# Three fused linear layers with LoRA adapters, quantised weights and expert gating

A Trainium2 kernel in raw Bass, and a series of changes to it. Each change is traced through the code, then its result is given.

The sync queue streams the 35 weight tiles of `TILES` through four `raw` slots; Pool adds the identity where needed, the scalar engine rounds each tile to a float32r high part, and the vector engine or Pool subtracts to get the low part. Each `product` call on PE is three matmuls (high by high, high by low, low by high) into PSUM. `run_chunk` multiplies the stacked matrix in `e_hi` and `e_lo` by `w1` and then by the quantised `w0`, and each chunk is evacuated back into the same buffers. Between the splits, numbered beats quantise `w0` block by block (blocks of 128 rows, called columns below) in seven levels on Pool, the scalar engine and the vector engine. A loop over four token groups then uses the merged weights, and counted semaphores order every step between the engines.

## The inputs

The reference program's inputs, by name, type and shape:

~~~text
x: float32 [8, 256, 1024]
condB_codebook: float32 [8]
itok_B_0_7: int32 [8]
itok_B_0_23: int32 [8]
itok_B_0_15: int32 [8]
L0_cond_weight: float32 [1024, 1024]
L0_cond_scale_log: float32 [1024, 8, 1]
L0_cond_lora_A: float32 [64, 1024]
L0_cond_lora_B: float32 [1024, 64]
L1_cond_W: float32 [1024, 1024]
L1_cond_Wr: float32 [8, 1024]
L1_cond_A: float32 [8, 16, 1024]
L1_cond_B: float32 [8, 1024, 16]
L2_cond_W: float32 [1024, 1024]
L2_cond_b: float32 [1024]
L2_cond_lora_As: float32 [32, 1024, 16]
L2_cond_lora_Bs: float32 [32, 16, 1024]
L3_cond_weight: float32 [16, 1024, 1024]
~~~

## The kernel

This version passes the check below. Parts that the changes do not touch are left out, as marked.

~~~python
from contextlib import ExitStack
import concourse.bass as bass
from concourse import mybir
F32 = mybir.dt.float32
F32R = mybir.dt.float32r
I32 = mybir.dt.int32
ALU = mybir.AluOpType
ACT = mybir.ActivationFunctionType
AX_X = mybir.AxisListType.X
P = 128
D = 1024
KT = D // P
NB = 8
TB = 256
TG = 512
G = NB * TB // TG
NE = 8
R1 = 16
ER = NE * R1
R0 = 64
R2 = 16
NL = 8
U0 = D
UE = U0 + NB * R2
A0 = UE + R2
UO = A0 + ER + NE
EW = UO + R2
TW = ER + NE + R2
S1W = (UE - 0) // 3
S2W = 436
assert 3 * S1W == UE and 3 * S2W >= UO and 3 * S2W <= EW and S1W + P <= 512
RAW = 4
TILES = [("bcat", 0)]
for _k in range(KT):
    TILES += [("w2", _k), ("w1", _k)]
TILES += [("as", 0), ("a", 0)]
TILES += [("w1", KT + _k) for _k in range(2 * KT)]
LEVELS = NL - 1
BEATS = KT * LEVELS
def phase1_plan():
    plan, beat = [], 0
    def beats(n):
        nonlocal beat
        out = [("beat", b) for b in range(beat, min(beat + n, BEATS + LEVELS + 1))]
        beat += len(out)
        return out
    for n, (kind, t) in enumerate(TILES):
        if kind == "w1" and t % KT == 1 and t > KT:
            plan += [("evac", t // KT - 1)]
        plan += [("split", n)]
        if kind == "w1":
            plan += beats(1 if t < KT else 2)
    plan += beats(4) + [("evac", 2)]
    plan += beats(BEATS + LEVELS + 1)
    return plan + [("evac", q) for q in (3, 4, 5)]
def chunk(q):
    return (0, q * S1W, S1W) if q < 3 else (1, (q - 3) * S2W, S2W)
def build(nc, x, cb, lang, id2, id3, w0, scale_log, lora_a, lora_bt, w1, wrt, at, bcat,
          w2t, b, las, lbs, w3t, y):
    plan = phase1_plan()
    with ExitStack() as ctx:
        def sb(name, shape, dt):
            return ctx.enter_context(nc.sbuf_tensor(name, shape, dt))
        def sem(name):
            return ctx.enter_context(nc.semaphore(name))
        e_hi = sb("e_hi", [P, KT, EW], F32R)
        e_lo = sb("e_lo", [P, KT, EW], F32R)
        with ExitStack() as early:
            w0_n = early.enter_context(nc.sbuf_tensor("w0_n", [P, KT, D], F32))
            w0_delta = early.enter_context(nc.sbuf_tensor("w0_delta", [P, KT, D], F32))
        w0_hi = sb("w0_hi", [P, KT, D], F32R)
        w0_lo = sb("w0_lo", [P, KT, D], F32R)
        ring_hi = sb("ring_hi", [P, 4, 512], F32R)
        ring_lo = sb("ring_lo", [P, 4, 512], F32R)
# ... lines 75 to 105 left out
        ps = ctx.enter_context(nc.psum_tensor("ps", [P, 8, 512], F32))
# ... lines 107 to 152 left out
        w3_hi = sem("w3_hi")
        w3_lo = sem("w3_lo")
        ring_free = sem("ring_free")
        now_ready = sem("now_ready")
        bs_hi1 = sem("bs_hi1")
        bs_done = sem("bs_done")
        t_done = sem("t_done")
        gate = sem("gate")
# ... lines 161 to 175 left out
        y_out = [sem(f"y_out{i}") for i in range(4)]
        block = ctx.enter_context(nc.Block())
        def raw_use(n):
            return n % RAW, 16 * (n // RAW + 1)
        as_n = TILES.index(("as", 0))
        def as_extra(n):
            return 16 * (NB - 1) if n >= as_n and n % RAW == as_n % RAW else 0
        def hi_count(n):
            return n + 1 + (n > TILES.index(("a", 0)))
        def diag_count(n):
            return sum(TILES[i][0] in ("w1", "w2") for i in range(n + 1))
        def by_pool(n):
            return TILES[n][0] == "w1" and TILES[n][1] % 2 == 1
        def lo_of(n):
            return (lo_pool if by_pool(n) else lo_done), sum(by_pool(i) == by_pool(n) for i in range(n + 1))
        stack_b, stack_a, stack_al = br_hi[:, 0:D], br_lo[:, 0:D], e_lo[:, KT - 1, 0:D]
        SET_RSCL, SET_END = 1, 23
        Y_BANKS = [[3, 4, 5, 6], [0, 2, 1, 7]]
        X_CREDIT, W3_CREDIT, BS_CREDIT, Y_CREDIT = 2, 2 * RAW, 2, 16
        GATE_STEPS, GATE_DV = 21, 14
        @block.sync
        def _(sp):
            sp.dma_start(ids_sb[0:1, 0, :], id2.rearrange("(o n) -> o n", o=1)).then_inc(s_ids, 16)
            sp.dma_start(ids_sb[0:1, 1, :], id3.rearrange("(o n) -> o n", o=1)).then_inc(s_ids, 16)
            def small(dst, src):
                sp.dma_start(dst, src).then_inc(s_small, 16)
            def load_raw(n):
                kind, t = TILES[n]
                slot, _ = raw_use(n)
                if n >= RAW:
                    sp.wait_ge(*lo_of(n - RAW))
                k = t % KT
                if kind == "as":
                    for i in range(NB):
                        a = sp.value_load(ids_sb[0:1, 0, i:i + 1], min_val=0, max_val=las.shape[0] - 1)
                        sp.dma_start(raw[:, slot, i * P:(i + 1) * P],
                                     las[bass.ds(a, 1)].rearrange("a p c -> p (a c)")).then_inc(s_raw[slot], 16)
                else:
                    src = {"bcat": bcat, "a": at}.get(kind)
                    if src is None:
                        src = (w1 if kind == "w1" else w2t)[k * P:(k + 1) * P, :]
                    sp.dma_start(raw[:, slot, :], src).then_inc(s_raw[slot], 16)
            def load_w0(t):
                sp.dma_start(w0_n[:, t, :], w0[t * P:(t + 1) * P, :]).then_inc(s_w0t[t], 16)
            for half in (slice(0, R0), slice(R0, P)):
                sp.dma_start(xraw[half, 0, :], lora_bt).then_inc(s_lora, 16)
                sp.dma_start(xraw[half, 1, :], lora_a).then_inc(s_lora, 16)
# ... lines 223 to 237 left out
            def load_x(g, i):
                sp.wait_ge(x_lo_done, 4 * g + i + 1)
                sp.dma_start(xraw[:, i % 2, :], x[bass.ds(g, 1), :, i * D:(i + 1) * D]
                             .rearrange("g p c -> p (g c)")).then_inc(s_x[i % 2], 16)
            def load_w3(g, j, k):
                slot = k % RAW
                a = sp.value_load(ids_sb[0:1, 1, bass.ds(2 * g + j, 1)], min_val=0,
                                  max_val=w3t.shape[0] - 1)
                sp.wait_ge(w3_lo, 2 * (16 * g + 8 * j + k + 1))
                sp.dma_start(raw[:, slot, :], w3t[bass.ds(a, 1), k * P:(k + 1) * P, :]
                             .rearrange("a p c -> p (a c)")).then_inc(s_w3[slot], 16)
            def load_bs(g):
                for j in range(2):
                    a = sp.value_load(ids_sb[0:1, 0, bass.ds(2 * g + j, 1)], min_val=0,
                                      max_val=lbs.shape[0] - 1)
                    sp.wait_ge(bs_done, 2 * (g + 1))
                    for c in range(3):
                        sp.dma_start(bs_raw[32 * c + R2 * j:32 * c + R2 * (j + 1), :],
                                     lbs[bass.ds(a, 1)].rearrange("a r c -> (a r) c")).then_inc(s_bs, 16)
            def group(g, last):
                load_bs(g)
                for k in range(KT):
                    load_w3(g, 0, k)
                if not last:
                    for i in range(4):
                        load_x(g + 1, i)
                for k in range(KT):
                    load_w3(g, 1, k)
            for i in range(4):
                load_x(0, i)
            with sp.Fori(0, G - 1) as g:
                group(g, False)
            group(G - 1, True)
        @block.gpsimd
        def _(pool):
            pool.memset(ident[:, :], 0.0).then_inc(s_ident, 1)
            pool.iota(iota_i[:, :], pattern=[[1, NE]], base=0, channel_multiplier=0).then_inc(s_iota, 1)
            pool.wait_ge(s_ident, 1)
            pool.affine_select(out=ident[:, :], in_=ident[:, :], compare_op=ALU.not_equal, fill=1.0, base=0,
                               pattern=[[-1, P]], channel_multiplier=1).then_inc(s_ident, 1)
            pool.memset(e_hi[:, :, UE:A0].bitcast(F32), 0.0).then_inc(s_zero, 1)
            pool.memset(e_lo[:, :, UE:A0].bitcast(F32), 0.0).then_inc(s_zero, 1)
            pool.memset(e_hi[:, :, UO:EW].bitcast(F32), 0.0).then_inc(s_zero, 1)
            pool.memset(e_lo[:, :, UO:EW].bitcast(F32), 0.0).then_inc(s_zero, 1)
            pool.memset(h2_tok[:, :, :], 0.0).then_inc(s_zero, 1)
            pool.wait_ge(s_ident, 2)
            def add_identity(n):
                kind, t = TILES[n]
                slot, landed = raw_use(n)
                d = raw[:, slot, (t % KT) * P:(t % KT + 1) * P]
                pool.wait_ge(s_raw[slot], landed + as_extra(n))
                pool.tensor_tensor(d, d, ident[:, :], ALU.add).then_inc(diag_done, 1)
            def split_lo(n):
                t = TILES[n][1]
                sl = slice(2 * (t % 2), 2 * (t % 2) + 2)
                pool.wait_ge(hi_done, hi_count(n))
                pool.tensor_tensor(ring_lo[:, sl, :], raw[:, n % RAW, :].rearrange("p (h c) -> p h c", h=2),
                                   ring_hi[:, sl, :].bitcast(F32), ALU.subtract).then_inc(lo_pool, 1)
            def make_n(j):
                if j == 0:
                    pool.wait_ge(s_set, SET_RSCL)
                pool.wait_ge(s_w0t[j], 16)
                pool.wait_ge(delta_out, 2 * (j + 1))
                pool.tensor_tensor(w0_n[:, j, :], w0_n[:, j, :], w0_delta[:, j, :], ALU.add).then_inc(n_done, 1)
                pool.wait_ge(n_done, 2 * j + 1)
                v = w0_n[:, j, :].rearrange("p (g c) -> p g c", g=NE)
                pool.tensor_tensor(v, v, rscl[:, j, :].unsqueeze(2).to_broadcast([P, NE, P]),
                                   ALU.mult).then_inc(n_done, 1)
            def ste(j):
                for h in range(2):
                    a, nn = lvl[j % 2][:, h, :], w0_n[:, j, h * 512:(h + 1) * 512]
                    pool.wait_ge(q_add, 14 * j + 12 + h + 1)
                    pool.tensor_tensor(a, a, nn, ALU.subtract).then_inc(q_ste, 1)
                    pool.wait_ge(q_ste, 4 * j + 2 * h + 1)
                    pool.tensor_tensor(a, a, nn, ALU.add).then_inc(q_ste, 1)
            def w0_identity(j):
                h, c = j * P // 512, j * P % 512
                d = acc[j % 2][:, h, c:c + P]
                pool.wait_ge(q_scaled, 2 * (j + 1))
                pool.tensor_tensor(d, d, ident[:, :], ALU.add).then_inc(q_diag, 1)
            make_n(0)
            for kind, n in plan:
                if kind == "split" and TILES[n][0] in ("w1", "w2"):
                    add_identity(n)
                    if by_pool(n):
                        split_lo(n)
                if kind == "beat":
                    j, level = divmod(n, LEVELS)
                    if level == 0 and 0 < j <= KT:
                        ste(j - 1)
                    if level == 1 and j + 1 < KT:
                        make_n(j + 1)
                    if level == 5 and j > 0:
                        w0_identity(j - 1)
            def now(g):
                pool.wait_ge(h2_mm, g)
                for j, at_col in ((0, UE), (1, UO)):
                    cols = bass.ds(U0 + R2 * j + 2 * R2 * g, R2)
                    pool.tensor_copy(e_hi[:, :, at_col:at_col + R2], e_hi[:, :, cols]).then_inc(now_ready, 1)
                    pool.tensor_copy(e_lo[:, :, at_col:at_col + R2], e_lo[:, :, cols]).then_inc(now_ready, 1)
                    pool.tensor_copy(br_now_hi[:, j, :], br_hi[:, cols]).then_inc(now_ready, 1)
                    pool.tensor_copy(br_now_lo[:, j, :], br_lo[:, cols]).then_inc(now_ready, 1)
            def w3_identity(g, j, k):
                slot = k % RAW
                d = raw[:, slot, k * P:(k + 1) * P]
                pool.wait_ge(s_w3[slot], 16 * (4 * g + 2 * j + k // RAW + 1))
                pool.tensor_tensor(d, d, ident[:, :], ALU.add).then_inc(w3_diag, 1)
            def group(g, last):
                for j in range(2):
                    for k in range(KT):
                        w3_identity(g, j, k)
                        if j == 0 and k == 5 and not last:
                            now(g + 1)
            pool.wait_ge(ev_lo, 6 * KT)
            now(0)
            with pool.Fori(0, G - 1) as g:
                group(g, False)
            group(G - 1, True)
        @block.scalar
        def _(act):
# ... lines 358 to 362 left out
            for i in range(2 * KT):
                j, h = divmod(i, 2)
                act.wait_ge(delta_mm, i + 1)
                act.activation(w0_delta[:, j, h * 512:(h + 1) * 512], ps[:, i % 8, :], ACT.Copy,
                               scale=0.5).then_inc(delta_out, 1)
            def split_hi(n):
                kind, t = TILES[n]
                slot, landed = raw_use(n)
                src = raw[:, slot, :]
                act.wait_ge(s_raw[slot], landed + as_extra(n))
                if kind in ("w1", "w2"):
                    act.wait_ge(diag_done, diag_count(n))
                if kind == "w1":
                    if t >= 2:
                        q_old, k_old = divmod(t - 2, KT)
                        if k_old == KT - 1:
                            act.wait_ge(bank_done, KT * (q_old + 1))
                        else:
                            act.wait_ge(w1_used, (KT - 1) * q_old + k_old + 1)
                    dst = ring_hi[:, 2 * (t % 2):2 * (t % 2) + 2, :]
                    src = src.rearrange("p (h c) -> p h c", h=2)
                elif kind == "w2":
                    dst = e_hi[:, t, 0:D]
                elif kind == "bcat":
                    dst = bc_hi[:, :]
                elif kind == "as":
                    dst = e_hi[:, :, U0:UE].rearrange("p k (b r) -> p k b r", b=NB)
                    src = src.rearrange("p (b k r) -> p k b r", b=NB, k=KT)
                elif kind == "a":
                    dst = e_hi[:, :, A0:A0 + ER]
                    src = src.rearrange("p (k c) -> p k c", k=KT)
                act.activation(dst, src, ACT.Copy).then_inc(hi_done, 1)
                if kind == "a":
                    act.activation(e_hi[:, :, A0 + ER:UO], wr_raw[:, :, :], ACT.Copy).then_inc(hi_done, 1)
            def beat(b):
                j, level = divmod(b, LEVELS)
                if j < KT:
                    for h in range(2):
                        if level > 0:
                            act.wait_ge(q_acc, 14 * j + 2 * (level - 1) + h + 1)
                            act.activation(lvl[j % 2][:, h, :], acc[j % 2][:, h, :], ACT.Identity,
                                           bias=dif[:, LEVELS - 1 - level:LEVELS - level]).then_inc(q_add, 1)
                if level == 0 and 0 < j <= KT:
                    for h in range(2):
                        act.wait_ge(q_acc, 14 * (j - 1) + 2 * (LEVELS - 1) + h + 1)
                        act.activation(lvl[(j - 1) % 2][:, h, :], acc[(j - 1) % 2][:, h, :], ACT.Identity,
                                       bias=cbt[:, 1, 0:1]).then_inc(q_add, 1)
                if level == 6 and j > 0:
                    act.wait_ge(q_diag, j)
                    act.activation(w0_hi[:, j - 1, :].rearrange("p (h c) -> p h c", h=2),
                                   acc[(j - 1) % 2][:, :, :], ACT.Copy).then_inc(q_hi, 1)
            def evac(q):
                step, c0, w = chunk(q)
                for m in range(KT):
                    act.wait_ge(bank_done, KT * q + m + 1)
                    ins = act.activation(e_hi[:, m, c0:c0 + w], ps[:, m, 0:w], ACT.Copy)
                    if step == 0 and m < 3:
                        ins.then_inc(ev_hi, 1)
                        ins = act.activation(br_hi[:, c0 + m * P:c0 + (m + 1) * P], ps[:, m, w:w + P], ACT.Copy)
                    ins.then_inc(ev_hi, 1)
            act.wait_ge(s_set, SET_END)
            for kind, n in plan:
                if kind == "split":
                    split_hi(n)
                elif kind == "beat":
                    beat(n)
                else:
                    evac(n)
            def split_x(g, i):
                act.wait_ge(s_x[i % 2], 16 * (2 * g + i // 2 + 1))
                act.activation(x_hi[:, 2 * i:2 * i + 2, :], xraw[:, i % 2, :].rearrange("p (c t) -> p c t", c=2),
                               ACT.Copy).then_inc(x_hi_done, 1)
            def split_w3(g, j, k):
                act.wait_ge(w3_diag, 16 * g + 8 * j + k + 1)
                for h in range(2):
                    old = 2 * k + h - 4
                    done = (2 * KT - 2) * (2 * g + j)
                    if old >= 0:
                        act.wait_ge(ring_free, done + (2 * KT - 2) + old + 1)
                    elif old < -2:
                        act.wait_ge(ring_free, done + (2 * KT - 2) + old + 3)
                    else:
                        act.wait_ge(y_mm, 4 * (2 * g + j) + 2 * (old + 3))
                    act.activation(ring_hi[:, (2 * k + h) % 4, :], raw[:, k % RAW, h * 512:(h + 1) * 512],
                                   ACT.Copy).then_inc(w3_hi, 1)
            def y_evac(g, j):
                for i in range(4):
                    n = 8 * g + 4 * j + i
                    h, t = divmod(i, 2)
                    act.wait_ge(y_mm, 4 + n + 1)
                    act.wait_ge(y_out[i], Y_CREDIT + 16 * (2 * g + j))
                    act.activation(tmp[:, i, :], ps[:, Y_BANKS[j][2 * t + h], :], ACT.Copy).then_inc(y_free, 1)
                    act.wait_ge(y_free, KT + n + 1)
                    act.dma_start(y[bass.ds(4 * g + 2 * j + t, 1), :, h * 512:(h + 1) * 512]
                                  .rearrange("t p c -> p (t c)"), tmp[:, i, :]).then_inc(y_out[i], 16)
# ... lines 458 to 504 left out
        def _(dve):
            steps = [0]
            def link(ins):
                steps[0] += 1
                ins.then_inc(s_set, 1)
                dve.wait_ge(s_set, steps[0])
            def minus(out, whole, hi):
                return dve.tensor_tensor(out, whole, hi.bitcast(F32), ALU.subtract)
            dve.memset(stack_al[R0:P, :].bitcast(F32), 0.0).then_inc(lora_lo, 1)
            dve.wait_ge(lora_hi, 1)
            minus(stack_b[R0:P, :], xraw[R0:P, 0, :], stack_b[R0:P, :]).then_inc(lora_lo, 1)
            dve.wait_ge(lora_hi, 2)
            minus(stack_al[0:R0, :], xraw[0:R0, 1, :], stack_a[0:R0, :]).then_inc(lora_lo, 1)
            dve.wait_ge(s_exp, 1)
            link(dve.reciprocal(rscl[:, :, :], scl[:, :, :]))
# ... lines 520 to 528 left out
            def s(i):
                return thr[:, i:i + 1]
            def tt(i):
                return cbt[:, 3, i:i + 1]
# ... lines 533 to 549 left out
            def split_lo(n):
                kind, t = TILES[n]
                slot, _ = raw_use(n)
                src = raw[:, slot, :]
                dve.wait_ge(hi_done, hi_count(n))
                if kind == "w1":
                    a, b_ = ring_lo, ring_hi
                    sl = slice(2 * (t % 2), 2 * (t % 2) + 2)
                    ins = minus(a[:, sl, :], src.rearrange("p (h c) -> p h c", h=2), b_[:, sl, :])
                elif kind == "w2":
                    if t == KT - 1:
                        dve.wait_ge(delta_mm, 2 * KT)
                    ins = minus(e_lo[:, t, 0:D], src, e_hi[:, t, 0:D])
                elif kind == "bcat":
                    ins = minus(bc_lo[:, :], src, bc_hi[:, :])
                elif kind == "as":
                    ins = minus(e_lo[:, :, U0:UE].rearrange("p k (b r) -> p k b r", b=NB),
                                src.rearrange("p (b k r) -> p k b r", b=NB, k=KT),
                                e_hi[:, :, U0:UE].rearrange("p k (b r) -> p k b r", b=NB))
                elif kind == "a":
                    ins = minus(e_lo[:, :, A0:A0 + ER], src.rearrange("p (k c) -> p k c", k=KT),
                                e_hi[:, :, A0:A0 + ER])
                ins.then_inc(lo_done, 1)
                if kind == "a":
                    dve.wait_ge(hi_done, hi_count(n) + 1)
                    minus(e_lo[:, :, A0 + ER:UO], wr_raw[:, :, :], e_hi[:, :, A0 + ER:UO]).then_inc(s_zero, 1)
            def beat(b):
                j, level = divmod(b, LEVELS)
                if level == 0 and j > 1:
                    p = j - 2
                    dve.wait_ge(q_hi, p + 1)
                    v = w0_hi[:, p, :].rearrange("p (h c) -> p h c", h=2)
                    minus(w0_lo[:, p, :].rearrange("p (h c) -> p h c", h=2), acc[p % 2][:, :, :],
                          v).then_inc(q_lo, 1)
                if j < KT:
                    for h in range(2):
                        nn = w0_n[:, j, h * 512:(h + 1) * 512]
                        a, l = acc[j % 2][:, h, :], lvl[j % 2][:, h, :]
                        k = LEVELS - 1 - level
                        if level == 0:
                            dve.wait_ge(n_done, 2 * (j + 1))
                            if j >= 2:
                                dve.wait_ge(q_lo, j - 1)
                            ins = dve.tensor_scalar(a, nn, s(k), dif[:, k:k + 1], ALU.is_gt, ALU.mult)
                        else:
                            dve.wait_ge(q_add, 14 * j + 2 * (level - 1) + h + 1)
                            ins = dve.scalar_tensor_tensor(out=a, in0=nn, scalar=s(k), in1=l,
                                                           op0=ALU.is_gt, op1=ALU.mult)
                        ins.then_inc(q_acc, 1)
                if level == 4 and 0 < j <= KT:
                    p = j - 1
                    for h in range(2):
                        dve.wait_ge(q_ste, 4 * p + 2 * (h + 1))
                        for c in range(4):
                            cols = slice(c * P, (c + 1) * P)
                            ins = dve.scalar_tensor_tensor(
                                out=acc[p % 2][:, h, cols], in0=lvl[p % 2][:, h, cols],
                                scalar=scl[:, p, 4 * h + c:4 * h + c + 1],
                                in1=w0_delta[:, p, h * 512 + c * P:h * 512 + (c + 1) * P],
                                op0=ALU.mult, op1=ALU.add)
                        ins.then_inc(q_scaled, 1)
            def evac(q):
                step, c0, w = chunk(q)
                for m in range(KT):
                    extra = 3 if step else min(m, 3)
                    base = (KT + 3) * min(q, 3) + KT * max(q - 3, 0)
                    brs = step == 0 and m < 3
                    dve.wait_ge(ev_hi, base + m + 1 + (min(m, 3) if step == 0 else 0) + (1 if brs else 0))
                    ins = minus(e_lo[:, m, c0:c0 + w], ps[:, m, 0:w], e_hi[:, m, c0:c0 + w])
                    if brs:
                        cols = slice(c0 + m * P, c0 + (m + 1) * P)
                        ins = minus(br_lo[:, cols], ps[:, m, w:w + P], br_hi[:, cols])
                    ins.then_inc(ev_lo, 1)
            for kind, n in plan:
                if kind == "split" and not by_pool(n):
                    split_lo(n)
                elif kind == "beat":
                    beat(n)
                elif kind == "evac":
                    evac(n)
                    if n == 2:
                        dve.wait_ge(*lo_of(len(TILES) - 1))
                        dve.sem_inc(w3_lo, W3_CREDIT)
            dve.wait_ge(q_lo, KT)
            dve.wait_ge(ev_lo, 6 * KT)
            dve.sem_inc(x_lo_done, X_CREDIT)
            dve.sem_inc(bs_done, BS_CREDIT)
            def split_x(g, i):
                dve.wait_ge(x_hi_done, 4 * g + i + 1)
                minus(x_lo[:, 2 * i:2 * i + 2, :], xraw[:, i % 2, :].rearrange("p (c t) -> p c t", c=2),
                      x_hi[:, 2 * i:2 * i + 2, :]).then_inc(x_lo_done, 1)
            def split_w3(g, j, k):
                for h in range(2):
                    n = 32 * g + 16 * j + 2 * k + h
                    dve.wait_ge(w3_hi, n + 1)
                    s4 = (2 * k + h) % 4
                    minus(ring_lo[:, s4, :], raw[:, k % RAW, h * 512:(h + 1) * 512],
                          ring_hi[:, s4, :]).then_inc(w3_lo, 1)
            def gating(g):
                n = [0]
                def step(ins):
                    n[0] += 1
                    ins.then_inc(gate, 1)
                    dve.wait_ge(gate, GATE_STEPS * g + n[0])
                def tile(j, c0, c1):
                    return ps[:, 5 + j, 0:2 * TW].rearrange("p (t c) -> p t c", t=2)[:, :, c0:c1]
                h0 = [R2, 0]
                dve.wait_ge(t_done, g + 1)
                for j in range(2):
                    bias = lbias[:, bass.ds(2 * g + j, 1), :].to_broadcast([P, 2, NE])
                    step(dve.tensor_tensor(lg[:, 2 * j:2 * j + 2, :], tile(j, h0[j] + ER, h0[j] + ER + NE),
                                           bias, ALU.add))
                io = iota_f[:, :].unsqueeze(1).to_broadcast([P, 4, NE])
                for i in range(2):
                    if i == 1:
                        step(dve.scalar_tensor_tensor(out=lg[:, :, :], in0=oh[:, 0, :, :], scalar=-3.0e38,
                                                      in1=lg[:, :, :], op0=ALU.mult, op1=ALU.add))
                    step(dve.tensor_reduce(mx[:, i, :], lg[:, :, :], AX_X, ALU.max))
                    step(dve.tensor_tensor(oh[:, 2, :, :], lg[:, :, :],
# ... lines 669 to 693 left out
            def group(g, last):
# ... lines 695 to 697 left out
                for h in range(2):
                    dve.wait_ge(bs_hi1, 2 * g + h + 1)
                    v = bs_half[h][32:64, :]
                    minus(v, bs_raw[32:64, h * 512:(h + 1) * 512], v).then_inc(bs_done, 1)
                dve.wait_ge(gt_hi_done, g + 1)
                minus(gt_lo, ps[:, 7, :], gt_hi).then_inc(gt_done, 1)
                dve.wait_ge(h2_hi_done, 2 * (g + 1))
                minus(h2_k[64:96, :], ps[0:32, 7, :], h2_k[0:32, :]).then_inc(h2_done, 1)
                for m in range(KT):
                    dve.wait_ge(x3_hi_done, KT * g + m + 1)
                    dve.scalar_tensor_tensor(out=x3_lo[:, m, :], in0=ps[:, m % 5, :], scalar=bias_col[:, m:m + 1],
                                             in1=x3_hi[:, m, :].bitcast(F32), op0=ALU.add,
                                             op1=ALU.subtract).then_inc(x3_done, 1)
                for k in range(2, KT):
                    split_w3(g, 0, k)
                    if k >= 4 and not last:
                        split_x(g + 1, k - 4)
                for k in range(KT):
                    split_w3(g, 1, k)
            for i in range(4):
                split_x(0, i)
            with dve.Fori(0, G - 1) as g:
                group(g, False)
            group(G - 1, True)
        @block.tensor
        def _(pe):
            def product(out, a, b_, start, stop, **kw):
                pe.matmul(out, a[0], b_[0], start=start, stop=False, **kw)
                pe.matmul(out, a[0], b_[1], start=False, stop=False, **kw)
                return pe.matmul(out, a[1], b_[0], start=False, stop=stop, **kw)
            pe.wait_ge(lora_lo, 3)
            for i in range(2 * KT):
                j, h = divmod(i, 2)
                if i >= 8:
                    pe.wait_ge(delta_out, i - 7)
                b_cols, a_cols = slice(j * P, (j + 1) * P), slice(h * 512, (h + 1) * 512)
                pe.matmul(ps[:, i % 8, :], stack_b[:, b_cols], stack_a[:, a_cols], start=True, stop=False)
                pe.matmul(ps[:, i % 8, :], stack_b[:, b_cols], stack_al[:, a_cols], start=False,
                          stop=True).then_inc(delta_mm, 1)
            def run_chunk(q):
                step, c0, w = chunk(q)
                for k in range(KT):
                    rhs = (e_hi[:, k, c0:c0 + w], e_lo[:, k, c0:c0 + w])
                    if step == 0:
                        t = KT * q + k
                        if q == 0:
                            pe.wait_ge(*lo_of(TILES.index(("w2", k))))
                        if q == 2 and k == 0:
                            pe.wait_ge(*lo_of(TILES.index(("as", 0))))
                        pe.wait_ge(*lo_of(TILES.index(("w1", t))))
                        lhs = (ring_hi, ring_lo)
                    else:
                        pe.wait_ge(q_lo, k + 1)
                        if q == 5 and k == 0:
                            pe.wait_ge(*lo_of(TILES.index(("a", 0))))
                            pe.wait_ge(s_zero, 6)
                    for m in range(KT):
                        if k == 0:
                            if q > 0:
                                pe.wait_ge(ev_lo, KT * (q - 1) + m + 1)
                            else:
                                pe.wait_ge(delta_out, KT + m + 1)
                        if step == 0:
                            a = tuple(r[:, 2 * (t % 2) + m // 4, (m % 4) * P:(m % 4 + 1) * P] for r in lhs)
                        else:
                            a = (w0_hi[:, k, m * P:(m + 1) * P], w0_lo[:, k, m * P:(m + 1) * P])
                        ins = product(ps[:, m, 0:w], a, rhs, k == 0, k == KT - 1, skip_group_check=True)
                        if step == 0 and m < 3:
                            cols = slice(c0 + m * P, c0 + (m + 1) * P)
                            ins = product(ps[:, m, w:w + P],
# ... lines 768 to 770 left out
                        if k == KT - 1:
                            ins.then_inc(bank_done, 1)
                        elif step == 0 and m == KT - 1:
                            ins.then_inc(w1_used, 1)
                        elif q == 3 and k == 0 and m < 2:
                            ins.then_inc((ring_free, y_mm)[m], (2 * KT - 2, 4)[m])
            for q in range(6):
# ... lines 778 to 793 left out
            def x3_main(g, m):
                if m < 3:
                    pe.wait_ge(y_free, KT * g + 5 + m)
                if m >= 5:
                    pe.wait_ge(x3_done, KT * g + m - 4)
                for k in range(KT):
                    cols = slice(m * P, (m + 1) * P)
                    ins = product(ps[:, m % 5, :], (e_hi[:, k, cols], e_lo[:, k, cols]),
                                  (x_hi[:, k, :], x_lo[:, k, :]), k == 0, False, skip_group_check=True)
                if m == KT - 1:
                    ins.then_inc(x_used, 1)
            def x3_close(g, m):
                cols = slice(m * P, (m + 1) * P)
                product(ps[:, m % 5, :], (br_hi[:, cols], br_lo[:, cols]), (gt_hi, gt_lo), False, False,
                        skip_group_check=True)
                ins = pe.matmul(ps[:, m % 5, :], bs_half[m // 4][:, (m % 4) * P:(m % 4 + 1) * P], h2_k[:, :],
                                start=False, stop=True, skip_group_check=True)
                ins.then_inc(x3_mm, 1)
            def turn_g(g):
                pe.wait_ge(g_done, 4 * (g + 1))
                pe.wait_ge(y_free, KT * g + 8)
                for t in range(4):
                    ins = pe.transpose(ps[:, 7, t * P:(t + 1) * P], g_tok[:, t, :], ident[:, :])
                ins.then_inc(gt_mm, 1)
            def h2_add(g):
                pe.wait_ge(gt_done, g + 1)
                for t in range(4):
                    j = t // 2
                    c0 = (t % 2) * TW + (0, TW - R2)[j]
                    cols = slice(t * P, (t + 1) * P)
                    ins = product(ps[:, 5 + j, c0:c0 + R2], (gt_hi[:, cols], gt_lo[:, cols]),
                                  (br_now_hi[:, j, :], br_now_lo[:, j, :]), False, True, skip_group_check=True)
                ins.then_inc(h2_mm, 1)
            def turn_h2(g):
                pe.wait_ge(h2_tok_done, 2 * (g + 1))
                for t in range(4):
                    ins = pe.matmul(ps[0:32, 7, t * P:(t + 1) * P], h2_tok[:, t, :], ident[:, :],
                                    start=True, stop=True)
                ins.then_inc(h2t_mm, 1)
            def y_product(g, j):
                banks = Y_BANKS[j]
                for k in range(KT):
                    if j == 0:
                        pe.wait_ge(x3_done, KT * g + max(k + 1, 5))
                    for h in range(2):
                        pe.wait_ge(w3_lo, W3_CREDIT + 32 * g + 16 * j + 2 * k + h + 1)
                        s4 = (2 * k + h) % 4
                        for t in range(2):
# ... lines 842 to 849 left out
            def group(g):
# ... lines 851 to 859 left out
                pe.wait_ge(h2_done, g + 1)
                pe.wait_ge(bs_done, BS_CREDIT + 2 * (g + 1))
                for m in range(5):
                    x3_close(g, m)
# ... lines 864 to 873 left out
def kernel(**inputs):
# ... lines 875 to 901 left out
    aps = [nc.dram_tensor(k, v.shape, mb.dt.from_np(v.dtype), kind="ExternalInput").ap()
           for k, v in arrays.items()]
    y = nc.dram_tensor("y", (NB * TB // P, P, D), mb.dt.float32, kind="ExternalOutput").ap()
# ... lines 905 to 908 left out
~~~

## The check

Each version is built for the chip and then run in the instruction-level simulator with its race detector on. The run must end, and the outputs must be finite and agree with the reference within bounds. A version can fail by a data race (a PSUM bank conflict among them), a semaphore race, a deadlock, NaN or inf, wrong values, a read of memory that it has not written, or a refusal by the build. The simulator fills memory that was never written with NaN and refuses most reads of bytes that still belong to an earlier tile.

## Change 1, to the kernel above

~~~diff
--- before.py
+++ after.py
@@ -740,10 +740,6 @@
                     rhs = (e_hi[:, k, c0:c0 + w], e_lo[:, k, c0:c0 + w])
                     if step == 0:
                         t = KT * q + k
-                        if q == 0:
-                            pe.wait_ge(*lo_of(TILES.index(("w2", k))))
-                        if q == 2 and k == 0:
-                            pe.wait_ge(*lo_of(TILES.index(("as", 0))))
                         pe.wait_ge(*lo_of(TILES.index(("w1", t))))
                         lhs = (ring_hi, ring_lo)
                     else:
~~~

The change removes from run_chunk the PE waits for the low parts of the w2 tiles and of the as tile, leaving the wait for each w1 tile. Two things are to be checked: whether every e_lo[:, k, 0:D] is complete before run_chunk(0) reads it under the w1 wait alone, and whether e_lo[:, :, U0:UE] is complete before run_chunk(2) reads it.

`by_pool` gives `w1` tiles with odd `t` to Pool, so `lo_of` returns `lo_pool` for them and `lo_done` for all others. `("w2", 1)` is tile 3 and `("w1", 1)` is tile 4. The vector engine writes `e_lo[:, 1, 0:D]` in `split_lo(3)` and raises `lo_done` to 4. Pool splits tile 4 and raises `lo_pool` to 1.

At `k == 0` PE waits for `lo_done` 3, which covers tiles 0 to 2. At `k == 1` the wait that remains is `lo_pool` 1. Pool's `split_lo(4)` waits for `hi_done` 5, a count raised by the scalar engine, and for nothing that `split_lo(3)` signals. PE then reads `e_lo[:, 1, 0:384]` with no order behind the subtraction that writes it: a data race.

`("as", 0)` is tile 17 and fills columns 1024 to 1152, inside chunk 2. That chunk opens on tile 27, which asks for `lo_done` 20. Tile 17 is the fourteenth tile on the vector engine's strict FIFO queue, so this place holds. The read at `k == 1` remains unordered.

Verdict: it fails with a data race.

Result: the version failed with a data race.

~~~text
RaceCondition: Single-core race (core 0)
READ(e_lo) without proper synchronization with prior op WRITE(e_lo) which is DVE instruction #32, but this READ is only synchronized with DVE instructions through #29.
Prior Instruction I-2474 : DVE TensorTensor wait:S[hi_done]>=4 out=[dt.float32r@e_lo_set+1320:[[10560, 128], [1, 1024]]] in=[dt.float32@raw_set+3072:[[4096, 128], [1, 1024]], dt.float32@e_hi_set+1320:[[10560, 128], [1, 1024]]] op=AluOpType.subtract  update:S[lo_done]++1
Current Instruction I-3497 :  PE Matmult out=[dt.float32@ps_set:[[4096, 128], [1, 384]]] in=[dt.float32r@e_lo_set+1320:[[10560, 128], [1, 384]], dt.float32r@ring_hi_set+1024:[[2048, 128], [1, 128]]] start_tensor_calc=False stop_tensor_calc=False tile_size=(128, 128) tile_position=(0, 0) 
~~~

## Change 2, to the kernel above

~~~diff
--- before.py
+++ after.py
@@ -41,7 +41,7 @@
     plan, beat = [], 0
     def beats(n):
         nonlocal beat
-        out = [("beat", b) for b in range(beat, min(beat + n, BEATS + LEVELS + 1))]
+        out = [("beat", b) for b in range(beat, min(beat + n, BEATS + LEVELS))]
         beat += len(out)
         return out
     for n, (kind, t) in enumerate(TILES):
@@ -51,7 +51,7 @@
         if kind == "w1":
             plan += beats(1 if t < KT else 2)
     plan += beats(4) + [("evac", 2)]
-    plan += beats(BEATS + LEVELS + 1)
+    plan += beats(BEATS + LEVELS)
     return plan + [("evac", q) for q in (3, 4, 5)]
 def chunk(q):
     return (0, q * S1W, S1W) if q < 3 else (1, (q - 3) * S2W, S2W)
@@ -185,7 +185,7 @@
         def diag_count(n):
             return sum(TILES[i][0] in ("w1", "w2") for i in range(n + 1))
         def by_pool(n):
-            return TILES[n][0] == "w1" and TILES[n][1] % 2 == 1
+            return TILES[n][0] == "w1" and TILES[n][1] >= KT
         def lo_of(n):
             return (lo_pool if by_pool(n) else lo_done), sum(by_pool(i) == by_pool(n) for i in range(n + 1))
         stack_b, stack_a, stack_al = br_hi[:, 0:D], br_lo[:, 0:D], e_lo[:, KT - 1, 0:D]
@@ -323,11 +323,11 @@
                         split_lo(n)
                 if kind == "beat":
                     j, level = divmod(n, LEVELS)
-                    if level == 0 and 0 < j <= KT:
+                    if level == 0 and j > 0:
                         ste(j - 1)
                     if level == 1 and j + 1 < KT:
                         make_n(j + 1)
-                    if level == 5 and j > 0:
+                    if level == 2 and j > 0:
                         w0_identity(j - 1)
             def now(g):
                 pool.wait_ge(h2_mm, g)
@@ -402,12 +402,12 @@
                             act.wait_ge(q_acc, 14 * j + 2 * (level - 1) + h + 1)
                             act.activation(lvl[j % 2][:, h, :], acc[j % 2][:, h, :], ACT.Identity,
                                            bias=dif[:, LEVELS - 1 - level:LEVELS - level]).then_inc(q_add, 1)
-                if level == 0 and 0 < j <= KT:
+                if level == 0 and j > 0:
                     for h in range(2):
                         act.wait_ge(q_acc, 14 * (j - 1) + 2 * (LEVELS - 1) + h + 1)
                         act.activation(lvl[(j - 1) % 2][:, h, :], acc[(j - 1) % 2][:, h, :], ACT.Identity,
                                        bias=cbt[:, 1, 0:1]).then_inc(q_add, 1)
-                if level == 6 and j > 0:
+                if level == 4 and j > 0:
                     act.wait_ge(q_diag, j)
                     act.activation(w0_hi[:, j - 1, :].rearrange("p (h c) -> p h c", h=2),
                                    acc[(j - 1) % 2][:, :, :], ACT.Copy).then_inc(q_hi, 1)
@@ -575,12 +575,6 @@
                     minus(e_lo[:, :, A0 + ER:UO], wr_raw[:, :, :], e_hi[:, :, A0 + ER:UO]).then_inc(s_zero, 1)
             def beat(b):
                 j, level = divmod(b, LEVELS)
-                if level == 0 and j > 1:
-                    p = j - 2
-                    dve.wait_ge(q_hi, p + 1)
-                    v = w0_hi[:, p, :].rearrange("p (h c) -> p h c", h=2)
-                    minus(w0_lo[:, p, :].rearrange("p (h c) -> p h c", h=2), acc[p % 2][:, :, :],
-                          v).then_inc(q_lo, 1)
                 if j < KT:
                     for h in range(2):
                         nn = w0_n[:, j, h * 512:(h + 1) * 512]
@@ -596,7 +590,7 @@
                             ins = dve.scalar_tensor_tensor(out=a, in0=nn, scalar=s(k), in1=l,
                                                            op0=ALU.is_gt, op1=ALU.mult)
                         ins.then_inc(q_acc, 1)
-                if level == 4 and 0 < j <= KT:
+                if level == 1 and j > 0:
                     p = j - 1
                     for h in range(2):
                         dve.wait_ge(q_ste, 4 * p + 2 * (h + 1))
@@ -608,6 +602,12 @@
                                 in1=w0_delta[:, p, h * 512 + c * P:h * 512 + (c + 1) * P],
                                 op0=ALU.mult, op1=ALU.add)
                         ins.then_inc(q_scaled, 1)
+                if level == 5 and j > 0:
+                    p = j - 1
+                    dve.wait_ge(q_hi, j)
+                    v = w0_hi[:, p, :].rearrange("p (h c) -> p h c", h=2)
+                    minus(w0_lo[:, p, :].rearrange("p (h c) -> p h c", h=2), acc[p % 2][:, :, :],
+                          v).then_inc(q_lo, 1)
             def evac(q):
                 step, c0, w = chunk(q)
                 for m in range(KT):
@@ -740,16 +740,11 @@
                     rhs = (e_hi[:, k, c0:c0 + w], e_lo[:, k, c0:c0 + w])
                     if step == 0:
                         t = KT * q + k
-                        if q == 0:
-                            pe.wait_ge(*lo_of(TILES.index(("w2", k))))
-                        if q == 2 and k == 0:
-                            pe.wait_ge(*lo_of(TILES.index(("as", 0))))
                         pe.wait_ge(*lo_of(TILES.index(("w1", t))))
                         lhs = (ring_hi, ring_lo)
                     else:
                         pe.wait_ge(q_lo, k + 1)
                         if q == 5 and k == 0:
-                            pe.wait_ge(*lo_of(TILES.index(("a", 0))))
                             pe.wait_ge(s_zero, 6)
                     for m in range(KT):
                         if k == 0:
~~~

The change gives Pool the low split of all w1 tiles from KT on, moves the closing w0 steps to earlier beats, and drops three PE waits. Two things are to be checked: whether e_lo[:, :, U0:UE] is complete before run_chunk(2) under a lo_pool wait, and whether the waits on q_ste, q_scaled, q_diag, q_hi and q_lo can all be met at their new beats.

`("as", 0)` is tile 17, and its subtraction raises `lo_done` to 18. Pool splits tiles 19 to 34, so tile 21 is its third, and `run_chunk(1)` waits for `lo_pool` 3 at `k == 2`. Tile 21 is loaded only after `sp.wait_ge(*lo_of(n - RAW))`, `lo_done` 18, and `add_identity(21)` waits for that load. `e_lo[:, :, U0:UE]` is therefore complete before `run_chunk(2)`. Tile 22 needs `lo_done` 19, tile 18's, before `lo_pool` 4. For `k` below 8, `("w1", k)` asks for `lo_done` 2k+3, which counts `("w2", k)`, tile 2k+1.

Column `p = j - 1` closes inside column `j`. The scalar step and `ste(p)` run at level 0 (`q_ste` to 4p+4), needing `q_acc` from level 6 of column p. Scaling follows at level 1 (`q_scaled` to 2p+2), `w0_identity` at 2 (`q_diag` to j), `w0_hi` at 4 (`q_hi` to j) and `w0_lo` at 5 (`q_lo` to j). Each wait asks for exactly the count of the step before it. Level 0 of column j asks for `q_lo` j-1, raised in column j-1. Beat 62 is level 6 of `j` 8, so `q_lo` reaches 8.

Verdict: it passes the check.

Result: the version passed the check.

## Change 3, to the kernel above

~~~diff
--- before.py
+++ after.py
@@ -30,6 +30,7 @@
 S2W = 436
 assert 3 * S1W == UE and 3 * S2W >= UO and 3 * S2W <= EW and S1W + P <= 512
 RAW = 4
+AHEAD = 2
 TILES = [("bcat", 0)]
 for _k in range(KT):
     TILES += [("w2", _k), ("w1", _k)]
@@ -185,7 +186,7 @@
         def diag_count(n):
             return sum(TILES[i][0] in ("w1", "w2") for i in range(n + 1))
         def by_pool(n):
-            return TILES[n][0] == "w1" and TILES[n][1] % 2 == 1
+            return TILES[n][0] == "w1" and TILES[n][1] % 4 == 99
         def lo_of(n):
             return (lo_pool if by_pool(n) else lo_done), sum(by_pool(i) == by_pool(n) for i in range(n + 1))
         stack_b, stack_a, stack_al = br_hi[:, 0:D], br_lo[:, 0:D], e_lo[:, KT - 1, 0:D]
@@ -293,12 +294,13 @@
                 pool.wait_ge(hi_done, hi_count(n))
                 pool.tensor_tensor(ring_lo[:, sl, :], raw[:, n % RAW, :].rearrange("p (h c) -> p h c", h=2),
                                    ring_hi[:, sl, :].bitcast(F32), ALU.subtract).then_inc(lo_pool, 1)
+            def add_delta(j):
+                pool.wait_ge(s_w0t[j], 16)
+                pool.wait_ge(delta_out, 2 * (j + 1))
+                pool.tensor_tensor(w0_n[:, j, :], w0_n[:, j, :], w0_delta[:, j, :], ALU.add).then_inc(n_done, 1)
             def make_n(j):
                 if j == 0:
                     pool.wait_ge(s_set, SET_RSCL)
-                pool.wait_ge(s_w0t[j], 16)
-                pool.wait_ge(delta_out, 2 * (j + 1))
-                pool.tensor_tensor(w0_n[:, j, :], w0_n[:, j, :], w0_delta[:, j, :], ALU.add).then_inc(n_done, 1)
                 pool.wait_ge(n_done, 2 * j + 1)
                 v = w0_n[:, j, :].rearrange("p (g c) -> p g c", g=NE)
                 pool.tensor_tensor(v, v, rscl[:, j, :].unsqueeze(2).to_broadcast([P, NE, P]),
@@ -315,17 +317,24 @@
                 d = acc[j % 2][:, h, c:c + P]
                 pool.wait_ge(q_scaled, 2 * (j + 1))
                 pool.tensor_tensor(d, d, ident[:, :], ALU.add).then_inc(q_diag, 1)
+            for n in range(AHEAD):
+                if TILES[n][0] in ("w1", "w2"):
+                    add_identity(n)
+            add_delta(0)
             make_n(0)
             for kind, n in plan:
-                if kind == "split" and TILES[n][0] in ("w1", "w2"):
-                    add_identity(n)
+                if kind == "split":
+                    if n + AHEAD < len(TILES) and TILES[n + AHEAD][0] in ("w1", "w2"):
+                        add_identity(n + AHEAD)
                     if by_pool(n):
                         split_lo(n)
                 if kind == "beat":
                     j, level = divmod(n, LEVELS)
                     if level == 0 and 0 < j <= KT:
                         ste(j - 1)
-                    if level == 1 and j + 1 < KT:
+                    if level == 2 and j + 1 < KT:
+                        add_delta(j + 1)
+                    if level == 3 and j + 1 < KT:
                         make_n(j + 1)
                     if level == 5 and j > 0:
                         w0_identity(j - 1)
@@ -608,6 +617,12 @@
                                 in1=w0_delta[:, p, h * 512 + c * P:h * 512 + (c + 1) * P],
                                 op0=ALU.mult, op1=ALU.add)
                         ins.then_inc(q_scaled, 1)
+                if level == 5 and j > 0:
+                    p = j - 1
+                    dve.wait_ge(q_hi, j)
+                    v = w0_hi[:, p, :].rearrange("p (h c) -> p h c", h=2)
+                    minus(w0_lo[:, p, :].rearrange("p (h c) -> p h c", h=2), acc[p % 2][:, :, :],
+                          v).then_inc(q_lo, 1)
             def evac(q):
                 step, c0, w = chunk(q)
                 for m in range(KT):
@@ -621,19 +636,15 @@
                         ins = minus(br_lo[:, cols], ps[:, m, w:w + P], br_hi[:, cols])
                     ins.then_inc(ev_lo, 1)
             for kind, n in plan:
-                if kind == "split" and not by_pool(n):
+                if kind == "split":
                     split_lo(n)
                 elif kind == "beat":
                     beat(n)
-                elif kind == "evac":
+                else:
                     evac(n)
-                    if n == 2:
-                        dve.wait_ge(*lo_of(len(TILES) - 1))
-                        dve.sem_inc(w3_lo, W3_CREDIT)
             dve.wait_ge(q_lo, KT)
             dve.wait_ge(ev_lo, 6 * KT)
             dve.sem_inc(x_lo_done, X_CREDIT)
-            dve.sem_inc(bs_done, BS_CREDIT)
             def split_x(g, i):
                 dve.wait_ge(x_hi_done, 4 * g + i + 1)
                 minus(x_lo[:, 2 * i:2 * i + 2, :], xraw[:, i % 2, :].rearrange("p (c t) -> p c t", c=2),
~~~

The change runs add_identity two tiles ahead, splits add_delta from make_n, moves all low splits to the vector engine, adds a w0_lo step at level 5, and removes the w3_lo and bs_done credits. Two things are to be checked: whether q_lo at k + 1 implies that w0_lo[:, k, :] is final, and whether the first waits in load_w3 and load_bs can be met.

The diff adds a subtraction into `w0_lo[:, p, :]` at `level == 5` with `p = j - 1`, and the one at `if level == 0 and j > 1:` with `p = j - 2` stays. Column 0 is written at beat 12 and again at beat 14, both behind `q_hi` 1. Between them the vector engine waits for `q_add` and `hi_done`, whose inputs from this engine were issued before the first write. `dve.wait_ge(q_lo, j - 1)` comes after the second. Two writes of `w0_lo[:, 0, :]` thus have no semaphore between them: a data race.

The queue is FIFO and both store the same difference, so that rewrite alone would not harm a chip. The count would: by beat 43 `q_lo` is 10 with columns 0 to 4 written, so the wait of `run_chunk(3)` for `q_lo` 6 is already met before column 5 exists.

`load_w3(0, 0, 0)` asks for `w3_lo` 2. `split_w3` raises it behind `w3_hi`, that behind `w3_diag`, that behind `s_w3`, which this very load raises. `load_bs(0)` lost its credit too. Both waits belong to group 0, so beat 14 comes first.

Verdict: it fails with a data race.

Result: the version failed with a data race.

~~~text
RaceCondition: Single-core race (core 0)
WRITE(w0_lo) without proper synchronization with prior op WRITE(w0_lo) which is DVE instruction #95, but this WRITE is only synchronized with DVE instructions through #94.
Prior Instruction I-2568 : DVE TensorTensor wait:S[q_hi]>=1 out=[dt.float32r@w0_lo_set:[[8192, 128], [1, 1024]]] in=[dt.float32@tmp_set:[[3072, 128], [1, 1024]], dt.float32@w0_hi_set:[[8192, 128], [1, 1024]]] op=AluOpType.subtract  update:S[q_lo]++1
Current Instruction I-2576 : DVE TensorTensor wait:S[q_hi]>=1 out=[dt.float32r@w0_lo_set:[[8192, 128], [1, 1024]]] in=[dt.float32@tmp_set:[[3072, 128], [1, 1024]], dt.float32@w0_hi_set:[[8192, 128], [1, 1024]]] op=AluOpType.subtract  update:S[q_lo]++1
~~~

## Change 4, to the kernel above

~~~diff
--- before.py
+++ after.py
@@ -30,6 +30,7 @@
 S2W = 436
 assert 3 * S1W == UE and 3 * S2W >= UO and 3 * S2W <= EW and S1W + P <= 512
 RAW = 4
+AHEAD = 2
 TILES = [("bcat", 0)]
 for _k in range(KT):
     TILES += [("w2", _k), ("w1", _k)]
@@ -185,7 +186,7 @@
         def diag_count(n):
             return sum(TILES[i][0] in ("w1", "w2") for i in range(n + 1))
         def by_pool(n):
-            return TILES[n][0] == "w1" and TILES[n][1] % 2 == 1
+            return TILES[n][0] == "w1" and TILES[n][1] % 4 == 99
         def lo_of(n):
             return (lo_pool if by_pool(n) else lo_done), sum(by_pool(i) == by_pool(n) for i in range(n + 1))
         stack_b, stack_a, stack_al = br_hi[:, 0:D], br_lo[:, 0:D], e_lo[:, KT - 1, 0:D]
@@ -293,12 +294,13 @@
                 pool.wait_ge(hi_done, hi_count(n))
                 pool.tensor_tensor(ring_lo[:, sl, :], raw[:, n % RAW, :].rearrange("p (h c) -> p h c", h=2),
                                    ring_hi[:, sl, :].bitcast(F32), ALU.subtract).then_inc(lo_pool, 1)
+            def add_delta(j):
+                pool.wait_ge(s_w0t[j], 16)
+                pool.wait_ge(delta_out, 2 * (j + 1))
+                pool.tensor_tensor(w0_n[:, j, :], w0_n[:, j, :], w0_delta[:, j, :], ALU.add).then_inc(n_done, 1)
             def make_n(j):
                 if j == 0:
                     pool.wait_ge(s_set, SET_RSCL)
-                pool.wait_ge(s_w0t[j], 16)
-                pool.wait_ge(delta_out, 2 * (j + 1))
-                pool.tensor_tensor(w0_n[:, j, :], w0_n[:, j, :], w0_delta[:, j, :], ALU.add).then_inc(n_done, 1)
                 pool.wait_ge(n_done, 2 * j + 1)
                 v = w0_n[:, j, :].rearrange("p (g c) -> p g c", g=NE)
                 pool.tensor_tensor(v, v, rscl[:, j, :].unsqueeze(2).to_broadcast([P, NE, P]),
@@ -315,17 +317,24 @@
                 d = acc[j % 2][:, h, c:c + P]
                 pool.wait_ge(q_scaled, 2 * (j + 1))
                 pool.tensor_tensor(d, d, ident[:, :], ALU.add).then_inc(q_diag, 1)
+            for n in range(AHEAD):
+                if TILES[n][0] in ("w1", "w2"):
+                    add_identity(n)
+            add_delta(0)
             make_n(0)
             for kind, n in plan:
-                if kind == "split" and TILES[n][0] in ("w1", "w2"):
-                    add_identity(n)
+                if kind == "split":
+                    if n + AHEAD < len(TILES) and TILES[n + AHEAD][0] in ("w1", "w2"):
+                        add_identity(n + AHEAD)
                     if by_pool(n):
                         split_lo(n)
                 if kind == "beat":
                     j, level = divmod(n, LEVELS)
                     if level == 0 and 0 < j <= KT:
                         ste(j - 1)
-                    if level == 1 and j + 1 < KT:
+                    if level == 2 and j + 1 < KT:
+                        add_delta(j + 1)
+                    if level == 3 and j + 1 < KT:
                         make_n(j + 1)
                     if level == 5 and j > 0:
                         w0_identity(j - 1)
~~~

The change runs add_identity two tiles ahead on Pool, splits add_delta out of make_n at later beats, and gives every low split to the vector engine. Two things are to be checked: whether each add_identity(n + AHEAD) can get its raw slot without a cycle through lo_done, and whether n_done still orders add_delta, make_n and the level 0 read of w0_n.

`TILES[n][1] % 4 == 99` is never true, so `lo_of(n)` is `lo_done` at n+1 for every tile. At split n Pool runs `add_identity(n + 2)`, whose load waits for `lo_done` n-1, raised by `split_lo(n - 2)`. That needs `split_hi(n - 2)`, which needs `add_identity(n - 2)`, issued by Pool at split n-4. The `w1_used` and `bank_done` waits there concern earlier tiles, and Pool has already passed the beats before split n-2. No wait in this chain points at Pool's step n or later, so there is no cycle. Tile 1 is handled in the `range(AHEAD)` loop and the rest follow in tile order, so `diag_count` still matches `diag_done`.

Pool calls `add_delta(0)` and `make_n(0)`, then `add_delta(j + 1)` at level 2 and `make_n(j + 1)` at level 3. `add_delta(j)` raises `n_done` to 2j+1, and `make_n(j)` waits for that and raises it to 2j+2. Level 0 of column j, at beat 7j, waits for 2j+2, which `make_n(j)` supplies four beats earlier, or before the plan starts for column 0. The `SET_RSCL` wait still stands before the multiplication by `rscl`.

Verdict: it passes the check.

Result: the version passed the check.

## Change 5, to the kernel above

~~~diff
--- before.py
+++ after.py
@@ -749,7 +749,6 @@
                     else:
                         pe.wait_ge(q_lo, k + 1)
                         if q == 5 and k == 0:
-                            pe.wait_ge(*lo_of(TILES.index(("a", 0))))
                             pe.wait_ge(s_zero, 6)
                     for m in range(KT):
                         if k == 0:
~~~

The change removes the PE wait for the low part of the a tile at the start of run_chunk(5), leaving the wait on s_zero. Two things are to be checked: whether s_zero can reach 6 only after the wr_raw subtraction in split_lo, and whether that increment also implies that e_lo[:, :, A0:A0 + ER] has been written.

Five Pool memsets each raise `s_zero` by 1, and the `wr_raw` subtraction in `split_lo` raises it once more: six increments, as many as `pe.wait_ge(s_zero, 6)` asks for. The wait passes only with all six done. Of the columns 872 to 1308 that `run_chunk(5)` reads, this covers 1296 to 1304 from `wr_raw` and the zeroed columns 1152 to 1168 and 1304 to 1308.

`("a", 0)` is tile 18. Pool takes tiles 4, 8, 12 and 16 before it, so it is the fifteenth tile on the vector engine, and the deleted line asked for `lo_done` 15. `run_chunk(1)` at `k == 0` waits for `("w1", 8)`, tile 19, which has even `t`: `lo_done` 16. The Trainium skill's PSUM page says that the VectorE queue is strict FIFO, so the sixteenth increment comes after the fifteenth. The subtraction that raises `s_zero` also follows tile 18's in that queue. Chunk 1's wait stands on PE's own queue four chunks earlier, so `e_lo[:, :, A0:A0 + ER]` is written before `run_chunk(5)` reads it.

Verdict: it passes the check.

Result: the version passed the check.
